# A change to a kernel

A Trainium2 kernel in raw Bass. Each change is traced through the code before it is run; then its result is given, and at the end why.

## The inputs

From the reference program:

~~~python
kernel_name = 'mk_lm_tower_d1_tok_ids1024_r4_e8c4a8'
~~~

The reference program's inputs, by name, type and shape:

~~~text
x: int32 [1, 2048]
L0_tok_weight: float32 [32000, 256]
L0_attn_w_cq: float32 [256, 96]
L0_attn_g_qnorm: float32 [96]
L0_attn_w_dq_nope: float32 [96, 512]
L0_attn_w_dq_rope: float32 [96, 1024]
L0_attn_w_ckv: float32 [256, 32]
L0_attn_g_kvnorm: float32 [32]
L0_attn_w_dk_nope: float32 [32, 512]
L0_attn_w_dv: float32 [32, 512]
L0_attn_w_krope: float32 [256, 64]
L0_attn_w_imp: float32 [256, 1]
L0_attn_w_selk: float32 [256, 1536]
L0_attn_w_selv: float32 [256, 512]
L0_attn_w_wink: float32 [256, 1536]
L0_attn_w_winv: float32 [256, 512]
L0_attn_w_gate: float32 [256, 3]
L0_attn_w_proj: float32 [512, 256]
L0_ffn_router_w: float32 [8, 256]
L0_ffn_w_gate: float32 [8, 512, 256]
L0_ffn_w_up: float32 [8, 512, 256]
L0_ffn_w_down: float32 [8, 256, 512]
~~~

## The kernel

This version passes the check below. Parts that the changes do not touch are left out, as marked.

~~~python
from contextlib import ExitStack
import concourse.bass as bass
from concourse import mybir
F32 = mybir.dt.float32
F32R = mybir.dt.float32r
BF16 = mybir.dt.bfloat16
I32 = mybir.dt.int32
ALU = mybir.AluOpType
ACT = mybir.ActivationFunctionType
AX = mybir.AxisListType
P = 128
T = 2048
C = 256
NT = T // P
KC = C // P
H = 16
NOPE, ROPE, HALF = 32, 64, 32
DQK = NOPE + ROPE
DV = 32
QL, KVL = 96, 32
KEEP = 64
# ... lines 22 to 24 left out
CH = 512
NJ = T // CH
WINDOW, SELECT, LATENT = 0, 1, 2
# ... lines 28 to 30 left out
E, F = 8, 512
# ... lines 32 to 39 left out
CQ0, CKV0, KR0, IMP0, GATE0, NS = 0, QL, QL + KVL, QL + KVL + ROPE, QL + KVL + ROPE + 1, QL + KVL + ROPE + 4
class Count:
    def __init__(self, eng, sem, base=0, after=None):
        self.eng, self.sem, self.base, self.n, self.after = eng, sem, base, 0, after
    def add(self, ins):
        self.n += 1
        return ins.then_inc(self.sem, 1)
# ... lines 47 to 60 left out
def embed(nc, g, a, x, weight):
# ... lines 62 to 67 left out
    with ExitStack() as ctx:
# ... lines 69 to 83 left out
        s = {k: ctx.enter_context(nc.semaphore("a_" + k)) for k in
             ("wq", "ws", "w", "wd", "wdhi", "wdlo", "whi", "idx", "gather", "act", "dve", "pe", "scale", "tern", "mean", "u", "h0st", "v", "const", "pre")}
        wst = [ctx.enter_context(nc.semaphore(f"a_wst{i}")) for i in range(3)]
        ld = [ctx.enter_context(nc.semaphore(f"a_w{i}")) for i in range(BUF)]
# ... lines 88 to 90 left out
        def _(sp):
            for n in range(NCHUNK):
# ... lines 93 to 96 left out
                if n == WEIGHTS_AT:
# ... lines 98 to 100 left out
                    for lo, w in ((CQ0, a["w_cq"]), (CKV0, a["w_ckv"]), (KR0, a["w_krope"]), (IMP0, a["w_imp"]), (GATE0, a["w_gate"])):
                        sp.dma_start(wsm[:, :, lo:lo + w.shape[1]], w.rearrange("(k p) n -> p k n", p=P)).then_inc(s["w"], 16)
                    sp.dma_start(wvw[:], a["w_winv"].rearrange("(k p) n -> p k n", p=P)).then_inc(s["w"], 16)
                    sp.dma_start(wd[QL:P, 0, :], a["w_dv"]).then_inc(s["wd"], 16)
                    sp.dma_start(wd[QL:P, 1, :], a["w_dk_nope"]).then_inc(s["wd"], 16)
            sp.dma_start(g.cos[:], a["cos4"]).then_inc(s["pre"], 16)
            sp.dma_start(g.sin[:], a["sin4"]).then_inc(s["pre"], 16)
            sp.dma_start(g.gains[:, 0:QL], a["g_qnorm"].rearrange("(o n) -> o n", o=1).to_broadcast([P, QL])).then_inc(s["pre"], 16)
            sp.dma_start(g.gains[:, QL:P], a["g_kvnorm"].rearrange("(o n) -> o n", o=1).to_broadcast([P, KVL])).then_inc(s["pre"], 16)
# ... lines 110 to 122 left out
        def _(pool):
# ... lines 124 to 155 left out
            nc.gpsimd.tensor_copy(g.wsm_hi[:], wsm[:]).then_inc(s["whi"], 1)
            nc.gpsimd.tensor_copy(g.wv_hi[:], wvw[:]).then_inc(s["whi"], 1)
            pool.wait_ge(s["whi"], 1)
            nc.gpsimd.tensor_tensor(g.wsm_lo[:], wsm[:], g.wsm_hi[:].bitcast(F32), ALU.subtract).then_inc(s["whi"], 1)
            pool.wait_ge(s["whi"], 2)
            nc.gpsimd.tensor_tensor(g.wv_lo[:], wvw[:], g.wv_hi[:].bitcast(F32), ALU.subtract).then_inc(s["whi"], 1)
# ... lines 162 to 175 left out
        def _(act):
            act.wait_ge(s["const"], 2)
            nc.scalar.activation(early[:], g.ones[:, 0:1], ACT.Sqrt)
            for n in range(NCHUNK):
# ... lines 180 to 184 left out
                if n == NCHUNK - 4:
                    act.wait_ge(s["wd"], 32)
                    nc.scalar.copy(g.wd_hi[QL:P], wd[QL:P]).then_inc(s["wdhi"], 1)
# ... lines 188 to 197 left out
        def _(dve):
            for n in range(NCHUNK):
# ... lines 200 to 202 left out
                if n == NCHUNK - 3:
                    dve.wait_ge(s["wdhi"], 1)
                    nc.vector.tensor_tensor(g.wd_lo[QL:P], wd[QL:P], g.wd_hi[QL:P].bitcast(F32), ALU.subtract).then_inc(s["wdlo"], 1)
# ... lines 206 to 225 left out
            def center(j):
                c = slice(4 * j, 4 * j + 4)
                dve.wait_ge(s["tern"], 4 * j + 4)
                nc.vector.tensor_scalar(mean[:, c], g.ksum[:, c], -1.0 / C, None, ALU.mult).then_inc(s["mean"], 1)
# ... lines 230 to 243 left out
def front_tasks():
    kw = [("kw", j, part) for j in range(NJ) for part in (1, 2)]
    kr = [("kr", j, n) for j in range(NJ) for n in range(2)]
    values = lambda b: [("v", b, t) for t in range(NT)]
    first = [("kw", j, 0) for j in range(NJ)]
    ranks = [("rank", c, 0) for c in range(NT)]
    second = merge(kw[:4] + [("lt", j, 0) for j in range(NJ)] + kr + kw[4:], values(WINDOW))
    half = len(second) // 2
    second = second[:half] + merge(second[half:], ranks[:EARLY])
    third = merge(ranks[EARLY:] + [None] * 4, [("q", j, part) for j in range(NJ) for part in range(3)] + [None] * 4,
                  [("kn", m, j) for m in range(NG) for j in range(NJ)] + values(LATENT))
    return first + second + [t for t in third if t]
TASKS = front_tasks()
# ... lines 257 to 268 left out
MADE = [o for t in TASKS for o in products(t)]
MN = {o: n for n, o in enumerate(MADE)}
NO = 3
# ... lines 272 to 274 left out
MAKE_NO = {o: sum(maker(u) == maker(o) for u in MADE[:n + 1]) for n, o in enumerate(MADE)}
TURNS = [t for t in TASKS if t[0] == "kr" and t[2] == 1 or t[0] in ("q", "kw") and t[2] == 2]
TURN_NO = {t: n for n, t in enumerate(TURNS)}
def project(nc, g, a):
    with ExitStack() as ctx:
        tile = lambda n, s, d=F32: ctx.enter_context(nc.sbuf_tensor(n, s, d))
        uT = tile("uT", [P, KC, T], F32R)
        lat_hi, lat_lo = tile("lat_hi", [P, T], F32R), tile("lat_lo", [P, T], F32R)
        cos, sin, cos_a, sin_a = g.cos, g.sin, tile("cos_a", [P, T]), tile("sin_a", [P, T])
        row = tile("row_all", [P, T])
        sm = tile("sm", [P, NT, NS])
# ... lines 286 to 289 left out
        less = tile("less", [P, 2, T], BF16)
        equal = tile("equal", [P, 2, P], BF16)
        turned = tile("turned0", [P, 4, CH])
        full = tile("full0", [P, NO, CH])
        st_hi, st_lo = tile("st_hi0", [P, NO, CH], F32R), tile("st_lo0", [P, NO, CH], F32R)
        values = g.scratch[:].rearrange("p n (h t d) -> p n h t d", h=H, d=DV)
        bank = [ctx.enter_context(nc.psum_tensor(f"b_ps{i}", [P, CH], F32)) for i in range(8)]
# ... lines 297 to 303 stand in the diff
        def turn_done(eng, n):
            if n >= 0:
                last = products(TURNS[n])[-1]
                eng.wait_ge(s["full_pool"], MAKE_NO[last])
        def full_free(eng, n):
            if n >= NO:
                eng.wait_ge(s["low"], n - NO + 1)
# ... lines 311 to 313 left out
        def _(sp):
            def row_trip(n):
# ... lines 316 to 321 left out
                sp.dma_start(row[:], g.row_dram[n:n + 1, :].to_broadcast([P, T])).then_inc(s[f"row{n}_in"], 16)
            def store(o):
                (kind, i, j), r = o
                n = MN[o]
                sp.wait_ge(s["low"], n + 1)
                for h, half in enumerate((st_hi, st_lo)):
                    if kind == "kn":
                        dst = g.kn_dram[h, i * P:(i + 1) * P, j * CH:(j + 1) * CH]
                    elif kind == "kr":
                        dst = g.kr_dram[h, :, i * CH:(i + 1) * CH]
                    else:
                        dst = (g.q_dram if kind == "q" else g.kw_dram)[h, 0, r, :, i * CH:(i + 1) * CH]
                    sp.dma_start(dst, half[0:rows_of(o), n % NO, :].bitcast(F32)).then_inc(s[f"st{n % NO}"], 16)
# ... lines 335 to 341 stand in the diff
                sp.dma_start(g.ut_dram[j], uT[:, :, j * CH:(j + 1) * CH].bitcast(F32)).then_inc(s["ust"], 16)
            row_trip(1)
            for j in range(NJ):
                for n, tab in enumerate((cos_a, sin_a)):
                    sp.dma_start(g.tab_dram[j, :, n * CH:(n + 1) * CH], tab[:, j * CH:(j + 1) * CH]).then_inc(s["tst"], 16)
            for n, t in enumerate(TASKS):
                if n >= 2:
                    for o in products(TASKS[n - 2]):
                        store(o)
                if t == ("q", 0, 0):
                    sp.wait_ge(s["llo"], NJ)
                    for j in range(NJ):
                        for i, half in enumerate((lat_hi, lat_lo)):
                            sp.dma_start(g.lat_dram[j, :, i * CH:(i + 1) * CH], half[0:QL, j * CH:(j + 1) * CH].bitcast(F32)).then_inc(s["lst"], 16)
                before = TASKS[n - 1]
                if n and before[0] == "v" and before[2] % 8 == 7:
                    store_values(before[1], before[2] // 8)
            for t in TASKS[-2:]:
                for o in products(t):
                    store(o)
            if TASKS[-1][0] == "v":
                store_values(LATENT, 1)
# ... lines 364 to 373 stand in the diff
            nc.gpsimd.tensor_tensor(sin_a[:], sin[:], row[:], ALU.mult).then_inc(s["ca"], 1)
            nc.gpsimd.tensor_tensor(cos_a[:], cos[:], row[:], ALU.mult).then_inc(s["ca"], 1)
            lowered = 0
            def lower(upto):
                for n in range(lowered, upto):
                    r = rows_of(MADE[n])
                    pool.wait_ge(s["up"], n + 1)
                    nc.gpsimd.tensor_tensor(st_lo[0:r, n % NO, :], full[0:r, n % NO, :], st_hi[0:r, n % NO, :].bitcast(F32), ALU.subtract).then_inc(s["low"], 1)
# ... lines 382 to 384 left out
            for t in TASKS:
                lowered = lower(behind.pop(0))
                if t in TURN_NO:
# ... lines 388 to 392 left out
                    for o, (x, y, op) in zip(products(t), sums):
                        n, r = MN[o], rows_of(o)
                        full_free(pool, n)
                        nc.gpsimd.tensor_tensor(full[0:r, n % NO, :], turned[0:r, x, :], turned[0:r, y, :], op).then_inc(s["full_pool"], 1)
                made += len(products(t))
                behind.append(made)
            lowered = lower(len(MADE))
            pool.wait_ge(s["low"], len(MADE))
        @block.tensor
        def _(pe):
# ... lines 403 to 413 left out
            for t in range(NT):
                if t >= 2:
                    pe.wait_ge(s["smev"], t - 1)
                for kc in range(KC):
                    for w in (g.wsm_hi, g.wsm_lo):
                        last = nc.tensor.matmul(bank[4 + t % 2][:, 0:NS], uT[:, kc, t * P:(t + 1) * P], w[:, kc, :],
                                                start=(kc == 0 and w is g.wsm_hi), stop=(kc == KC - 1 and w is g.wsm_lo))
# ... lines 421 to 437 left out
            def ring_task(t):
# ... lines 439 to 464 left out
                elif kind == "v":
                    pe.wait_ge(s["llo"], NJ)
                    for m, (l, w) in enumerate(((lat_hi, g.wd_hi), (lat_hi, g.wd_lo), (lat_lo, g.wd_hi))):
                        last = nc.tensor.matmul(b[:], l[QL:P, j * P:(j + 1) * P], w[QL:P, 0, :], start=(m == 0), stop=(m == 2))
                elif kind == "kn":
                    pe.wait_ge(s["llo"], NJ)
                    for m, (w, l) in enumerate(((g.wd_hi, lat_hi), (g.wd_hi, lat_lo), (g.wd_lo, lat_hi))):
                        last = nc.tensor.matmul(b[:], w[QL:P, 1, i * P:(i + 1) * P], l[QL:P, j * CH:(j + 1) * CH], start=(m == 0), stop=(m == 2))
                else:
                    pe.wait_ge(s["llo"], NJ)
                    cols = slice(j * P, (j + 1) * P)
                    c = slice(i * CH, (i + 1) * CH)
                    for m, (w, l) in enumerate(((0, lat_hi), (0, lat_lo), (1, lat_hi))):
                        last = nc.tensor.matmul(b[:], g.wq0[:, w, cols], l[0:QL, c], start=(m == 0), stop=(m == 2))
# ... lines 479 to 486 left out
        def _(act):
# ... lines 488 to 496 left out
            for t in range(NT):
                act.wait_ge(s["sm"], t + 1)
                nc.scalar.activation(sm[:, t, :], bank[4 + t % 2][:, 0:NS], ACT.Copy, scale=g.rstd[:, t:t + 1]).then_inc(s["smev"], 1)
            raised = 0
            def raise_up(upto):
                for n in range(raised, upto):
                    o = MADE[n]
                    r = rows_of(o)
                    if n >= NO:
                        act.wait_ge(s[f"st{n % NO}"], 32 * (n // NO))
                    act.wait_ge(s[maker(o)], MAKE_NO[o])
                    nc.scalar.copy(st_hi[0:r, n % NO, :], full[0:r, n % NO, :]).then_inc(s["up"], 1)
                return max(raised, upto)
            made = 0
            for n, t in enumerate(TASKS):
                kind, i, j = t
                if n == 3:
                    act.wait_ge(s["ls"], 1)
                    nc.scalar.activation(ss[:], ss[:], ACT.Sqrt).then_inc(s["lrt"], 1)
                b = bank[TN[t] % RING] if t in TN else None
                if kind == "v":
# ... lines 518 to 524 stand in the diff
                    x_done(act, t)
                    nc.scalar.copy(lat_hi[:, i * CH:(i + 1) * CH], b[:]).then_inc(s["lhi"], 1)
                elif READ_BY.get(t) == "x_act":
                    o = MN[t, 0]
                    x_done(act, t)
                    full_free(act, o)
                    nc.scalar.copy(full[:, o % NO, :], b[:]).then_inc(s["x_act"], 1)
# ... lines 532 to 535 left out
            raised = raise_up(len(MADE))
        @block.vector
        def _(dve):
# ... lines 539 to 542 left out
            v.add(nc.vector.scalar_tensor_tensor(var[:], var[:], -1.0 / C, g.nonzero[:], ALU.mult, ALU.add))
            v.wait()
            v.add(nc.vector.tensor_scalar(var[:], var[:], inv2[:, 0:1], 1.0 / C, ALU.mult, ALU.mult))
# ... lines 546 to 572 left out
            def latent_sums():
                v.add(nc.vector.tensor_tensor(square, sm[:, :, 0:P], sm[:, :, 0:P], ALU.mult))
                v.wait()
                v.add(nc.vector.tensor_reduce(ss[:, 0, :], square[:, :, 0:QL], axis=AX.X, op=ALU.add))
                v.add(nc.vector.tensor_reduce(ss[:, 1, :], square[:, :, QL:P], axis=AX.X, op=ALU.add))
                v.wait()
                v.add(nc.vector.tensor_scalar(ss[:, 0, :], ss[:, 0, :], 1.0 / QL, 1e-6, ALU.mult, ALU.add))
                v.add(nc.vector.tensor_scalar(ss[:, 1, :], ss[:, 1, :], 1.0 / KVL, 1e-6, ALU.mult, ALU.add))
                v.wait()
                dve.sem_inc(s["ls"], 1)
            def latents():
# ... lines 584 to 589 left out
                nc.vector.tensor_tensor(sm[:, :, 0:P], sm[:, :, 0:P], g.gains[:].unsqueeze(1).to_broadcast([P, NT, P]), ALU.mult).then_inc(s["lat"], 1)
            def compare(c):
# ... lines 592 to 600 left out
                v.add(nc.vector.scalar_tensor_tensor(equal[:, k, :], row[:, n:n + P], sc, g.strict[:], ALU.is_equal, ALU.mult))
# ... lines 602 to 604 left out
            for n, t in enumerate(TASKS):
                kind, i, j = t
                c = slice(i * CH, (i + 1) * CH)
# ... lines 608 to 613 left out
                elif kind == "kw" and j == 0:
# ... lines 615 to 618 left out
                    nc.vector.tensor_tensor(full[:, o % NO, :], b[:], row[:, c], ALU.mult).then_inc(s["x_dve"], 1)
                    dve.wait_ge(s["x_dve"], READ_NO[t])
                    dve.sem_inc(s["full_dve"], 1)
                elif kind in ("kw", "q") and j:
                    cs, sn = (cos, sin) if kind == "q" else (cos_a, sin_a)
# ... lines 624 to 633 left out
                elif kind == "kr":
# ... lines 635 to 637 left out
                    nc.vector.tensor_tensor(turned[0:ROPE, j, :], b[0:ROPE, :], (cos, sin)[j][0:ROPE, c], ALU.mult).then_inc(s["x_dve"], 1)
# ... lines 639 to 648 left out
            v.add(nc.vector.tensor_scalar(g.gates[:], bank[6][:, 0:3], 1.0 / T, None, ALU.mult))
            dve.wait_ge(s["rank"], NT)
            v.add(nc.vector.tensor_copy(g.ranks[:], bank[7][:, 0:NT]))
            v.wait()
def select(nc, g, a):
    with ExitStack() as ctx:
        tile = lambda n, s, d=F32: ctx.enter_context(nc.sbuf_tensor(n, s, d))
# ... lines 656 to 662 stand in the diff
        wk = tile("wselk", [P, KC, H * DQK])
        wv = tile("wselv", [P, KC, H * DV])
        ktm = tile("ks_tok", [KEEP, H, DQK])
        krt = tile("ks_rot", [KEEP, H, DQK])
        kt1, kt2 = tile("ks_t1", [KEEP, H, HALF]), tile("ks_t2", [KEEP, H, HALF])
        kt3, kt4 = tile("ks_t3", [KEEP, H, HALF]), tile("ks_t4", [KEEP, H, HALF])
        ck, sk = tile("ck", [KEEP, HALF]), tile("sk", [KEEP, HALF])
# ... lines 670 to 677 left out
        bank = [ctx.enter_context(nc.psum_tensor(f"s_ps{i}", [P, CH], F32)) for i in range(8)]
        s = {k: nc.alloc_semaphore("s_" + k) for k in
             ("w", "t", "p", "v", "flag", "run", "pos", "hot", "sel", "selc", "selr", "ks", "ks_read", "rope", "kt", "khi", "klo", "vsc", "vone", "st", "ge", "gx", "c1",
              "q", "kw", "low", "m", "m_read", "part", "nm", "turn", "turn_c", "rows", "ones")}
# ... lines 682 to 685 left out
        def _(sp):
            sp.dma_start(wk[:], a["w_selk"].rearrange("(k p) n -> p k n", p=P)).then_inc(s["w"], 16)
            sp.dma_start(wv[:], a["w_selv"].rearrange("(k p) n -> p k n", p=P)).then_inc(s["w"], 16)
            for n, (half, dram, sem) in enumerate(((q_hi, g.q_dram[0], "q"), (kw_hi, g.kw_dram[0], "kw"), (q_lo, g.q_dram[1], "low"), (kw_lo, g.kw_dram[1], "low"))):
                for r in range(3):
                    row = (0, NOPE, NOPE + HALF)[r]
                    sp.dma_start(half[row:row + NOPE, :].bitcast(F32), dram[0, r, 0:NOPE, :]).then_inc(s[sem], 16)
                if n == 1:
                    sp.dma_start(ck[:], a["cos_tok"]).then_inc(s["t"], 16)
                    sp.dma_start(sk[:], a["sin_tok"]).then_inc(s["t"], 16)
            sp.wait_ge(s["khi"], 4)
            sp.wait_ge(s["c1"], 4)
            sp.dma_start(g.ks_dram[:, 0:QA, :].rearrange("h r k -> r h k"), khi[:].bitcast(F32)).then_inc(s["st"], 16)
            sp.wait_ge(s["klo"], 4)
            sp.dma_start(g.ks_dram[:, QA:QA + DQK, :].rearrange("h r k -> r h k"), klo[:].bitcast(F32)).then_inc(s["st"], 16)
            sp.wait_ge(s["turn_c"], 1)
# ... lines 702 to 707 stand in the diff
        @block.gpsimd
        def _(pool):
            nc.gpsimd.memset(part[:], -3.0e38).then_inc(s["part"], 1)
            nc.gpsimd.memset(zero[:], 0.0).then_inc(s["p"], 1)
            pool.wait_ge(s["part"], 1)
            pool.wait_ge(s["p"], 1)
# ... lines 714 to 719 left out
            c1.add(nc.gpsimd.tensor_copy(khi[DQK:QA, :, :].rearrange("r h k -> r (h k)"),
                                         g.onehot[DQK:QA, SELECT:SELECT + 1].to_broadcast([NB, H * P])))
# ... lines 722 to 724 left out
            c1.add(nc.gpsimd.tensor_copy(kw_hi[DQK:QA, :], g.onehot[DQK:QA, WINDOW:WINDOW + 1].to_broadcast([NB, T])))
            c1.wait()
        @block.tensor
        def _(pe):
# ... lines 729 to 742 left out
                    ins.then_inc(s["m"], 1)
                    n += 1
                return n
            pe.wait_ge(s["flag"], 1)
            nc.tensor.matmul(bank[0][:, 0:NT], g.strict[:], flag[:], start=True, stop=False)
            pe.wait_ge(s["run"], 1)
# ... lines 749 to 755 stand in the diff
            for t in range(NT):
                last = nc.tensor.matmul(bank[0][0:KEEP, NT:NT + 1], hot[:, t, :].bitcast(F32), g.rstd[:, t:t + 1], start=(t == 0), stop=(t == NT - 1))
            last.then_inc(s["sel"], 1)
            pe.wait_ge(s["w"], 32)
            pe.wait_ge(s["selc"], 1)
            for n in range(4):
                for kc in range(KC):
                    w = wk[:, kc, n * CH:(n + 1) * CH] if n < 3 else wv[:, kc, :]
                    last = nc.tensor.matmul(bank[(3, 4, 5, 2)[n]][0:KEEP, :], selT[:, kc, :], w, start=(kc == 0), stop=(kc == KC - 1))
# ... lines 765 to 767 left out
            for h in range(H):
                last = nc.tensor.transpose(bank[h // 8][0:DQK, (h % 8) * KEEP:(h % 8 + 1) * KEEP], krt[:, h, :], g.ident[0:KEEP, 0:KEEP])
# ... lines 770 to 772 left out
            for n in range(2):
                pe.wait_ge(s["ks_read"], 3)
                for r in range(8):
                    last = nc.tensor.matmul(bank[3 + n][:, r * KEEP:(r + 1) * KEEP], q_hi[0:DQK, (8 * n + r) * P:(8 * n + r + 1) * P],
                                            khi[0:DQK, 0, 0:KEEP], start=True, stop=True)
# ... lines 778 to 781 left out
        def _(act):
# ... lines 783 to 786 left out
            for r in range(0, P, KEEP):
                nc.scalar.activation(vs[r:r + KEEP], bank[2][0:KEEP, :].rearrange("p (h d) -> p h d", h=H), ACT.Copy, scale=sel_rstd[:, 0:1]).then_inc(s["vsc"], 1)
# ... lines 789 to 792 left out
            for n in range(2):
                for r in range(0, P, KEEP):
                    nc.scalar.copy(khi[0:DQK, 8 * n:8 * n + 8, r:r + KEEP], bank[n][0:DQK, :].rearrange("p (h k) -> p h k", h=8)).then_inc(s["khi"], 1)
        @block.vector
        def _(dve):
# ... lines 798 to 807 left out
                return n
            nc.vector.tensor_scalar(flag[:], g.ranks[:], float(KEEP), None, ALU.is_lt).then_inc(s["flag"], 1)
            dve.wait_ge(s["flag"], 1)
            dve.wait_ge(s["p"], 1)
            v.add(nc.vector.tensor_tensor_scan(run[:], flag[:], zero[:], 0.0, ALU.add, ALU.add))
            v.wait()
            nc.vector.tensor_tensor(run[:], run[:], flag[:], ALU.subtract).then_inc(s["run"], 1)
# ... lines 815 to 825 stand in the diff
            v.wait()
            v.add(nc.vector.tensor_scalar(g.gates[:], gm[:, 2:5], gm[:, 5:6], None, ALU.mult))
            dve.wait_ge(s["sel"], 1)
            v.add(nc.vector.tensor_copy(selT[:, 0, :], bank[1][:, 0:KEEP]))
            nc.vector.tensor_copy(selT[:, 1, :], bank[2][:, 0:KEEP]).then_inc(s["selc"], 1)
            dve.wait_ge(s["sel"], 2)
            nc.vector.tensor_copy(sel_rstd[:], bank[0][0:KEEP, NT:NT + 1]).then_inc(s["selr"], 1)
            v.wait()
            dve.wait_ge(s["selr"], 1)
            for n in range(4):
                if n < 3:
                    dve.wait_ge(s["ks"], n + 1)
                    nc.vector.tensor_scalar(ktm[:].rearrange("p h d -> p (h d)")[:, n * CH:(n + 1) * CH], bank[3 + n][0:KEEP, :], sel_rstd[:, 0:1], None,
# ... lines 839 to 843 left out
            cb = ck[:].unsqueeze(1).to_broadcast([KEEP, H, HALF])
            sbc = sk[:].unsqueeze(1).to_broadcast([KEEP, H, HALF])
# ... lines 846 to 855 left out
            half = (done + len(maxima)) // 2
            done = maxima_of(done, half)
            for n in range(2):
                dve.wait_ge(s["khi"], 2 * n + 2)
                for r in range(0, P, KEEP):
                    nc.vector.tensor_tensor(klo[:, 8 * n:8 * n + 8, r:r + KEEP], bank[n][0:DQK, :].rearrange("p (h k) -> p h k", h=8),
                                            khi[0:DQK, 8 * n:8 * n + 8, r:r + KEEP].bitcast(F32), ALU.subtract).then_inc(s["klo"], 1)
# ... lines 863 to 865 left out
            for n in range(2):
                dve.wait_ge(s["m"], len(maxima) + n + 1)
                v.add(nc.vector.tensor_reduce(nm[:, NT + 8 * n:NT + 8 * n + 8], bank[3 + n][:].rearrange("p (q k) -> p q k", k=KEEP),
# ... lines 869 to 902 left out
    bank, before = {}, {}
# ... lines 904 to 906 left out
        bank[o], before[o] = n, owner[n]
# ... lines 908 to 944 left out
NO = 3
# ... lines 946 to 959 left out
def attend(nc, g, a):
    with ExitStack() as ctx:
# ... lines 962 to 988 left out
        s = {k: ctx.enter_context(nc.semaphore("h_" + k)) for k in
# ... lines 990 to 1047 left out
        def _(sp):
# ... lines 1049 to 1060 left out
            def load_kw(h, n):
# ... lines 1062 to 1064 left out
                half = (kw_hi[h % 2], kw_lo)[n]
# ... lines 1066 to 1068 left out
            def load_k1(h):
                if h >= 1:
                    wait_unit(sp, "scores", h - 1, LAST_UNIT[LATENT])
                for n, half in enumerate((k1_hi, k1_lo)):
                    sp.dma_start(half[0:NOPE, :].bitcast(F32), g.kn_dram[n, h * NOPE:(h + 1) * NOPE, :]).then_inc(s["k1"], 16)
# ... lines 1074 to 1085 left out
            def load_kw_inputs(n):
# ... lines 1087 to 1091 left out
                sp.dma_start(in_t[:, 4, :], g.row_dram[0:1, j * CH:(j + 1) * CH].to_broadcast([P, CH])).then_inc(s["in_kw"], 16)
# ... lines 1093 to 1100 left out
            def store_out(gr, j, what, part):
                n = OUTS[("out", gr, what, j, part)]
                sp.wait_ge(s["up"], n + 1)
                low_done(sp, n)
                dram = g.q_dram if what == "q" else g.kw_dram
                for i, half in enumerate((st_hi, st_lo)):
                    sp.dma_start(dram[i, gr, part, :, j * CH:(j + 1) * CH], half[:, n % NO, :].bitcast(F32)).then_inc(s[f"st{n % NO}"], 16)
            def outputs_stored(gr):
                last = 24 * gr
                for n in range(NO):
                    sp.wait_ge(s[f"st{n}"], 32 * len(range(n, last, NO)))
# ... lines 1112 to 1116 left out
            def store_sums(h, br):
                sp.wait_ge(s["s_read"], read_count(ORDER[br], NJ - 1, h))
                dst = g.sums_dram[h % 2, br].rearrange("(jj two c) -> two jj c", jj=2, c=CH)
                for r in range(2):
                    sp.dma_start(dst[r:r + 1], low_sum[64 * r + DV:64 * r + DV + 1, low_slot(ORDER[br])]).then_inc(s[f"low{low_slot(ORDER[br])}"], 16)
# ... lines 1122 to 1130 left out
            def load_weight(h):
# ... lines 1132 to 1135 left out
                for j in range(NJ):
                    sp.dma_start(weight[j * DV:(j + 1) * DV], src[j:j + 1].to_broadcast([DV, 3, CH])).then_inc(s["weight"], 16)
# ... lines 1138 to 1142 left out
            for n, half in enumerate((k1_hi, k1_lo)):
                sp.dma_start(half[NOPE:DQK, :].bitcast(F32), g.kr_dram[n]).then_inc(s["k1r"], 16)
# ... lines 1145 to 1215 left out
        def turn_sum(pool, t, r):
            if t[0] == "prep" and t[4] == 2:
# ... lines 1218 to 1222 left out
                nc.gpsimd.tensor_tensor(full[:, n % NO, :], turned[:, x, :], turned[:, y, :], op).then_inc(s["back"], 1)
        def turn_low(pool, t, part):
            if t[0] == "prep" and t[4] == (2 if part else 0) and (part or t[2] == "kw"):
                n = out_number(t, part)
                pool.wait_ge(s["up"], n + 1)
                nc.gpsimd.tensor_tensor(st_lo[:, n % NO, :], full[:, n % NO, :], st_hi[:, n % NO, :].bitcast(F32), ALU.subtract).then_inc(s["low_pool"], 1)
        def lower(eng, h, i):
            c, low = width(i)
# ... lines 1231 to 1240 left out
        def _(pool):
            def split_low(h):
                raw, up = vals[LATENT][:, :, 2 * DV:3 * DV], vals[LATENT][:, :, DV:2 * DV]
                pool.wait_ge(s["v_up"], split_number(h, LATENT))
                nc.gpsimd.tensor_tensor(raw, raw.bitcast(F32), up.bitcast(F32), ALU.subtract).then_inc(s["v_low_l"], 1)
# ... lines 1246 to 1262 left out
        def round_up(act, t, part):
            if t[0] == "prep" and t[4] == (2 if part else 0):
                n = out_number(t, part)
                if n >= NO:
                    act.wait_ge(s[f"st{n % NO}"], 32 * (n // NO))
# ... lines 1268 to 1276 left out
                nc.scalar.copy(st_hi[:, n % NO, :], src).then_inc(s["up"], 1)
        @block.scalar
        def _(act):
# ... lines 1280 to 1291 left out
            for h in range(H):
                for i in range(NU):
# ... lines 1294 to 1297 left out
                    c, low = width(i)
# ... lines 1299 to 1306 left out
                    nc.scalar.activation(prob[low:P, i % NPROB, c:CH], ps_s[i % 3][low:P, c:CH], ACT.Exp, scale=SCALE).then_inc(s["p_full"], 1)
# ... lines 1308 to 1319 left out
        def three(out, hi, lo, xhi, xlo, mid=None, rows=None):
# ... lines 1321 to 1388 left out
        def pe_values(pe, h, i):
# ... lines 1390 to 1400 left out
            c, low = width(i)
# ... lines 1402 to 1419 left out
        def dve_task(dve, t):
# ... lines 1421 to 1449 left out
            else:
# ... lines 1451 to 1456 left out
                if part == 0:
                    o = out_number(t, 0)
                    if what == "q":
                        dve.wait_ge(s["up"], o + 1)
                        nc.vector.tensor_tensor(st_lo[:, o % NO, :], bank[:], st_hi[:, o % NO, :].bitcast(F32), ALU.subtract).then_inc(s["low_dve"], 1)
                        low_done(dve, o)
                        dve.sem_inc(s["x_read"], 1)
                    else:
                        full_free(dve, o)
                        nc.vector.tensor_tensor(full[:, o % NO, :], bank[:], tab[:, 4, :], ALU.mult).then_inc(s["x_read"], 1)
                        dve.wait_ge(s["x_read"], n + 1)
                        dve.sem_inc(s["full"], 1)
                else:
                    k = 0 if what == "q" else 2
                    cos, sin = tab[:, k, :], tab[:, k + 1, :]
                    x = batch(t)
                    if part == 1:
# ... lines 1474 to 1476 left out
                        nc.vector.tensor_tensor(turned[:, 1, :], bank[:], sin, ALU.mult).then_inc(s["x_read"], 1)
                    else:
                        nc.vector.tensor_tensor(turned[:, 2, :], bank[:], sin, ALU.mult)
                        nc.vector.tensor_tensor(turned[:, 3, :], bank[:], cos, ALU.mult).then_inc(s["x_read"], 1)
# ... lines 1481 to 1516 left out
        def _(dve):
            def split_low(h):
                raw, up = vals[WINDOW][:, :, 2 * DV:3 * DV], vals[WINDOW][:, :, DV:2 * DV]
                dve.wait_ge(s["v_up"], split_number(h, WINDOW))
                nc.vector.tensor_tensor(raw, raw.bitcast(F32), up.bitcast(F32), ALU.subtract).then_inc(s["v_low_w"], 1)
            for b in range(NB):
                r = ORDER.index(b)
                nc.vector.tensor_copy(gates[:, r, :], g.gates[:, GATE[b]:GATE[b] + 1].to_broadcast([P, NT])).then_inc(s["gset"], 1)
            for half, b in ((k1_hi, LATENT), (kw_hi[1], WINDOW)):
                nc.vector.tensor_copy(half[DQK:QA, :], g.onehot[DQK:QA, b:b + 1].to_broadcast([NB, T])).then_inc(s["ones"], 1)
# ... lines 1527 to 1567 left out
def mix(nc, g, a, out):
    with ExitStack() as ctx:
# ... lines 1570 to 1587 left out
        hot = tile("hot12", [P, 2, NT, E])
# ... lines 1589 to 1607 left out
        bank = [ctx.enter_context(nc.psum_tensor(f"m_ps{i}", [P, CH], F32)) for i in range(8)]
        s = {k: ctx.enter_context(nc.semaphore("m_" + k)) for k in
# ... lines 1610 to 1613 left out
        def _(sp):
# ... lines 1615 to 1624 left out
            sp.dma_start(g.x2_dram[T:T + P, :], zrow[:]).then_inc(s["x2st"], 16)
# ... lines 1626 to 1637 left out
        def _(pool):
# ... lines 1639 to 1691 left out
            pool.wait_ge(s["slots"], 1)
# ... lines 1693 to 1791 left out
        def _(dve):
# ... lines 1793 to 1795 left out
            def residual(t):
# ... lines 1797 to 1799 left out
                nc.vector.scalar_tensor_tensor(h1[:, t, :], h0[:, t, :], g.inv[:, 0:1], bank[2 + t % 2][:, 0:C], ALU.mult, ALU.add).then_inc(s["h1"], 1)
# ... lines 1801 to 1859 left out
            def gate(scores, m, best, n):
# ... lines 1861 to 1865 left out
                nc.vector.tensor_tensor(best, sc["tie"][:], wide(top["t"][:]), ALU.is_equal).then_inc(s["best"], 1)
# ... lines 1867 to 1878 left out
            nc.vector.tensor_tensor(both[:], em(hot[:, 0]), em(hot[:, 1]), ALU.add).then_inc(s["both"], 1)
# ... lines 1880 to 1907 left out
            for q in range(4):
                n = slice(8 * q, 8 * q + 8)
                nc.vector.tensor_tensor(ohb[:, n, :], iota_b[:].unsqueeze(1).to_broadcast([P, 8, P]),
                                        sb[:, n].unsqueeze(2).to_broadcast([P, 8, P]), ALU.is_equal).then_inc(s["ohb"], 1)
# ... lines 1912 to 1920 left out
            nc.vector.tensor_copy(g.slot_tok[:], idf[:]).then_inc(s["slots"], 1)
# ... lines 1922 to 1926 left out
            dve.wait_ge(s["slots"], 1)
            dve.wait_ge(s["tiles"], 1)
def experts(nc, g, a, out):
    with ExitStack() as ctx:
# ... lines 1931 to 1933 left out
        wt = [[tile(f"wt{i}_{n}", [P, 6, CH], F32R) for n in ("hi", "lo")] for i in range(2)]
        xt = [[tile(f"xt{i}_{n}", [P, KC, TOK], F32R) for n in ("hi", "lo")] for i in range(2)]
# ... lines 1936 to 1943 left out
        s = {k: ctx.enter_context(nc.semaphore("e_" + k)) for k in
# ... lines 1945 to 1958 left out
        def _(pool):
# ... lines 1960 to 1971 left out
            for i in range(NTL):
                for f in range(FB):
                    n = FB * i + f
                    pool.wait_ge(s["hi"], n + 1)
                    nc.gpsimd.tensor_tensor(h_lo[:, i % 2, f, :], hm[:, n % 2, :], h_hi[:, i % 2, f, :].bitcast(F32), ALU.subtract).then_inc(s["lo"], 1)
# ... lines 1977 to 1984 left out
        def _(pe):
# ... lines 1986 to 1993 left out
            def gate_up(i):
                hi, lo = wt[i % 2]
# ... lines 1996 to 2011 left out
            def down(i):
                hi, lo = wt[i % 2]
                pe.wait_ge(s["lo"], FB * (i + 1))
# ... lines 2015 to 2031 left out
        def _(act):
# ... lines 2033 to 2046 left out
            def upper_h(i, f):
# ... lines 2048 to 2051 left out
                nc.scalar.copy(h_hi[:, i % 2, f, :], hm[:, n % 2, :]).then_inc(s["hi"], 1)
            def weigh(i):
                for q in range(HT):
# ... lines 2055 to 2058 left out
                    nc.scalar.activation(yw[:, i % 2, q, :], ps_y[q][:, 0:C], ACT.Copy, scale=g.slot_w[:, n:n + 1]).then_inc(s["yw"], 1)
# ... lines 2060 to 2084 left out
        def _(dve):
# ... lines 2086 to 2098 left out
            for i in range(NTL):
                for f in range(FB):
# ... lines 2101 to 2105 left out
                    if n >= 2:
                        dve.wait_ge(s["lo"], n - 1)
# ... lines 2108 to 2116 left out
def layer(nc, a, out):
    g = Tiles()
    scratch = lambda n, *s: nc.dram_tensor(n + "_scratch", list(s), F32).ap()
    g.h0_dram, g.row_dram = scratch("h0", P, NT * C), scratch("row", 2, T)
    g.wq_dram, g.wkw_dram = scratch("wq", NG, QL, 2 * 3 * P), scratch("wkw", NG, P, 2 * KC * 3 * P)
    g.ut_dram, g.lat_dram, g.tab_dram = scratch("ut", NJ, P, KC, CH), scratch("lat", NJ, QL, 2 * CH), scratch("tab", NJ, P, 2 * CH)
    g.q_dram, g.kw_dram = scratch("q", 2, NG, 3, P, T), scratch("kw", 2, NG, 3, P, T)
    g.kn_dram, g.kr_dram = scratch("kn", 2, H * NOPE, T), scratch("kr", 2, ROPE, T)
    g.v_dram, g.ks_dram = scratch("v", 2, H, P, NT * DV), scratch("ks", H, QA + DQK, P)
    g.sums_dram, g.inv_dram = scratch("sums", 2, 3, T), scratch("inv", 2, 3, T)
    g.x2_dram = scratch("x2", T + P, C)
    g.o_dram = scratch("o", H, P, CH)
    with ExitStack() as ctx:
        tile = lambda n, s, d=F32: ctx.enter_context(nc.sbuf_tensor(n, s, d))
        g.ident, g.ones = tile("ident", [P, P]), tile("ones", [P, P])
        g.ident16, g.mask_qk, g.mask_kq = tile("ident16", [P, P], BF16), tile("mask_qk", [P, P], BF16), tile("mask_kq", [P, P], BF16)
        g.gates, g.onehot, g.inv = tile("gates", [P, 3]), tile("onehot", [QA, NB]), tile("inv", [P, 1])
        g.before = tile("before", [P, CH], BF16)
        with ExitStack() as mid:
            with ExitStack() as front:
                tile = lambda n, s, d=F32: front.enter_context(nc.sbuf_tensor(n, s, d))
# ... lines 2138 to 2151 stand in the diff
                g.v_one = mid.enter_context(nc.sbuf_tensor("v_one", [P, H, P], F32R, side="right"))
                g.head0 = mid.enter_context(nc.sbuf_tensor("head_first", [P, 4, T], F32R, side="right"))
                with nc.cleanup_on_exit():
                    select(nc, g, a)
            attend(nc, g, a)
        g.tile_e = ctx.enter_context(nc.sbuf_tensor("tile_e", [P, NTL], I32))
        g.slot_tok = ctx.enter_context(nc.sbuf_tensor("slot_tok", [P, NCOL], I32))
        g.slot_w = ctx.enter_context(nc.sbuf_tensor("slot_w", [P, NCOL], F32))
        g.raw = [ctx.enter_context(nc.sbuf_tensor(f"raw{i}", [P, 6, CH], F32)) for i in range(2)]
        g.xg = [ctx.enter_context(nc.sbuf_tensor(f"xg{i}", [P, TOK // P, C], F32)) for i in range(2)]
        g.raw_in = [ctx.enter_context(nc.semaphore(f"raw_in{i}")) for i in range(2)]
        g.xg_in = [ctx.enter_context(nc.semaphore(f"xg_in{i}")) for i in range(2)]
# ... lines 2164 to 2172 left out
_OUTS = [((1, T, C), "float32")]
def rope_tables():
    import numpy as np
    f = (np.float32(1.0) / np.power(np.float32(10000.0), np.arange(0, ROPE, 2, dtype=np.float32) / np.float32(ROPE))).astype(np.float32)
    angle = np.outer(np.arange(T, dtype=np.float32), f).astype(np.float32)
    c, s = np.cos(angle), np.sin(angle)
    return {"cos4": np.tile(c.T, (4, 1)), "sin4": np.tile(s.T, (4, 1)), "cos_tok": c[:KEEP].copy(), "sin_tok": s[:KEEP].copy()}
# ... lines 2180 to 2186 left out
def expert_layout(gate, up, down):
    import numpy as np
    rows = lambda w: np.asarray(w).transpose(0, 2, 1).reshape(E, KC, P, F).transpose(0, 2, 1, 3).reshape(E, P, KC * F)
    cols = np.asarray(down).transpose(0, 2, 1).reshape(E, FB, P, C).transpose(0, 2, 1, 3).reshape(E, P, FB * C)
    return {"experts_w": np.concatenate([rows(gate), rows(up), cols], axis=2)}
# ... lines 2192 to 2210 left out
~~~

## The check

Each version is built for the chip and then run in the instruction-level simulator with its race detector on. The run must end, and the outputs must be finite and agree with the reference within bounds. A version can fail by a data race, a semaphore race, a deadlock, NaN or inf, wrong values, a read of memory that it has not written, or a refusal by the build. The simulator fills memory that was never written with NaN and refuses most reads of bytes that still belong to an earlier tile. The race detector takes semaphore waits and drains, with what follows from them, as order. Queue order serves between TensorE's matmuls and transposes, except in the row-tile case below; on another engine it does not order a compute instruction's write after an earlier compute instruction's read, whatever the distance. It also counts as data races, when nothing orders them, two engines on one PSUM bank and 32-partition quadrant, reads included; two matmuls from different row tiles of one tiling mode into one bank and quadrant; and two Pool instructions in which different Q7 cores both read or both write the same 16 partitions, the cores being counted from each operand's start partition. A wait on an engine's compute instruction covers its earlier compute instructions. Most reads of SBUF or PSUM bytes last written under another tensor's name are refused, padding included.

## Change 1, to the kernel above

~~~diff
--- before.py
+++ after.py
@@ -297,7 +297,7 @@
         s = {k: nc.alloc_semaphore("b_" + k) for k in
              ("var", "std", "rt", "rstd", "tr", "ut", "turn_r", "turn_c", "row0", "row1", "row0_in", "row1_in", "sm", "smev", "imp", "ca", "rot", "gt",
               "ls", "lrt", "lat", "lhi", "llo", "v", "x", "x_act", "x_dve", "less", "rank", "turn", "full_act", "full_dve", "full_pool",
-              "up", "low", "st0", "st1", "st2", "ust", "tst", "lst", "vst0", "vst1", "ranks")}
+              "up", "low", "st0", "st1", "st2", "ust", "tst", "lst", "ranks")}
         block = ctx.enter_context(nc.Block())
         def x_done(eng, t):
             eng.wait_ge(s["x"], TN[t] + 1)
@@ -335,7 +335,7 @@
             def store_values(b, half):
                 sp.wait_ge(s["x_act"], READ_NO["v", b, 8 * half + 7])
                 sp.dma_start(g.v_dram[1 if b == WINDOW else 0, :, :, half * 8 * DV:(half + 1) * 8 * DV].rearrange("h p n -> p h n"),
-                             values[:, half].rearrange("p h t d -> p h (t d)")).then_inc(s[f"vst{half}"], 16)
+                             values[:, half].rearrange("p h t d -> p h (t d)")).then_inc(g.v_stored[half], 16)
             row_trip(0)
             sp.wait_ge(s["ut"], 8)
             for j in range(NJ):
@@ -364,10 +364,6 @@
             sp.wait_ge(s["ust"], 16 * NJ)
             sp.wait_ge(s["tst"], 32 * NJ)
             sp.wait_ge(s["lst"], 32 * NJ)
-            for n in range(2):
-                sp.wait_ge(s[f"vst{n}"], 32)
-            for n in range(NO):
-                sp.wait_ge(s[f"st{n}"], 32 * len(range(n, len(MADE), NO)))
         @block.gpsimd
         def _(pool):
             pool.wait_ge(s["row0_in"], 16)
@@ -518,7 +514,7 @@
                     half = j // 8
                     x_done(act, t)
                     if i == LATENT and j % 8 == 0:
-                        act.wait_ge(s[f"vst{half}"], 16)
+                        act.wait_ge(g.v_stored[half], 16)
                     nc.scalar.activation(values[:, half, :, j % 8, :], b[:].rearrange("p (h d) -> p h d", h=H), ACT.Copy,
                                          scale=g.rstd[:, j:j + 1] if i == WINDOW else 1.0).then_inc(s["x_act"], 1)
                 elif kind == "lt":
@@ -656,7 +652,7 @@
         flag = tile("flag", [P, NT])
         run = tile("flag_run", [P, NT])
         zero = tile("zero16", [P, NT])
-        pos = tile("pos", [P, NT])
+        pos, slots1 = tile("pos", [P, NT]), tile("slots_one", [P, KEEP])
         hot = tile("hot", [P, NT, KEEP], F32R)
         sel_rstd = tile("sel_rstd", [KEEP, 1])
         selT = tile("selT", [P, KC, KEEP])
@@ -702,6 +698,8 @@
             for r, b in enumerate((WINDOW, SELECT)):
                 sp.dma_start(q_hi[DQK + b:DQK + b + 1, :].bitcast(F32).rearrange("o (t q) -> o t q", q=P),
                              nm_t[r * NT:(r + 1) * NT, :].bitcast(F32)).then_inc(s["rows"], 16)
+            for n in range(2):
+                sp.wait_ge(g.v_stored[n], 32)
             sp.wait_ge(s["low"], 96)
             sp.wait_ge(s["rows"], 32)
             sp.wait_ge(s["st"], 32)
@@ -749,7 +747,7 @@
             nc.tensor.matmul(bank[0][:, 0:NT], g.ones[:], run[:], start=False, stop=True).then_inc(s["pos"], 1)
             done = max_products(done, early)
             for t in range(NT):
-                pe.wait_ge(s["hot"], t + 1)
+                pe.wait_ge(s["hot"], 2 * t // NT + 1)
                 for kc in range(KC):
                     last = nc.tensor.matmul(bank[1 + kc][:, 0:KEEP], g.U[:, t, kc * P:(kc + 1) * P], hot[:, t, :], start=(t == 0), stop=(t == NT - 1))
             last.then_inc(s["sel"], 1)
@@ -815,11 +813,14 @@
             v.add(nc.vector.tensor_reduce(gm[:, 0:1], g.gates[:], axis=AX.X, op=ALU.max))
             v.wait()
             nc.vector.tensor_scalar(gm[:, 0:1], gm[:, 0:1], -1.0, None, ALU.mult).then_inc(s["ge"], 1)
+            v.add(nc.vector.tensor_scalar(slots1[:], g.slots[:], 1.0, None, ALU.add))
             dve.wait_ge(s["pos"], 1)
-            v.add(nc.vector.tensor_copy(pos[:], bank[0][:, 0:NT]))
+            v.add(nc.vector.scalar_tensor_tensor(pos[:], bank[0][:, 0:NT], 1.0, flag[:], ALU.add, ALU.mult))
             v.wait()
-            for t in range(NT):
-                nc.vector.tensor_scalar(hot[:, t, :], g.slots[:], pos[:, t:t + 1], flag[:, t:t + 1], ALU.is_equal, ALU.mult).then_inc(s["hot"], 1)
+            for n in range(2):
+                c = slice(n * NT // 2, (n + 1) * NT // 2)
+                nc.vector.tensor_tensor(hot[:, c, :], slots1[:].unsqueeze(1).to_broadcast([P, NT // 2, KEEP]),
+                                        pos[:, c].unsqueeze(2).to_broadcast([P, NT // 2, KEEP]), ALU.is_equal).then_inc(s["hot"], 1)
             done = maxima_of(done, early)
             dve.wait_ge(s["gx"], 1)
             v.add(nc.vector.reciprocal(gm[:, 5:6], gm[:, 1:2]))
@@ -2138,14 +2139,16 @@
                 g.rstd, g.imp, g.ranks = (tile(n, [P, NT]) for n in ("rstd", "imp", "ranks"))
                 g.ksum, g.nonzero = tile("ksum", [P, NT]), tile("nonzero", [P, NT])
                 g.strict, g.slots, g.ones16 = tile("strict", [P, P]), tile("slots", [P, KEEP]), tile("ones16", [P, 1], BF16)
-                g.gains, g.cos, g.sin = tile("gains", [P, QL + KVL]), tile("cos", [P, T]), tile("sin", [P, T])
-                g.wsm_hi, g.wsm_lo = (tile("wsm_" + n, [P, KC, NS], F32R) for n in ("hi", "lo"))
-                g.wv_hi, g.wv_lo = (tile("wv_" + n, [P, KC, CH], F32R) for n in ("hi", "lo"))
-                g.wd_hi, g.wd_lo = (tile("wd_" + n, [P, 2, CH], F32R) for n in ("hi", "lo"))
-                g.wq0, g.wkw0 = tile("wq_first", [QL, 2, 3 * P], F32R), tile("wkw_first", [P, 2, KC, 3 * P], F32R)
                 g.U = tile("U", [P, NT, C], F32R)
+                g.scratch = tile("scratch", [P, 2, NT * C])
+                g.v_stored = [front.enter_context(nc.semaphore(f"v_stored{n}")) for n in range(2)]
                 with ExitStack() as small:
-                    g.scratch = small.enter_context(nc.sbuf_tensor("scratch", [P, 2, NT * C], F32, side="right"))
+                    tile = lambda n, s, d=F32: small.enter_context(nc.sbuf_tensor(n, s, d))
+                    g.gains, g.cos, g.sin = tile("gains", [P, QL + KVL]), tile("cos", [P, T]), tile("sin", [P, T])
+                    g.wsm_hi, g.wsm_lo = (tile("wsm_" + n, [P, KC, NS], F32R) for n in ("hi", "lo"))
+                    g.wv_hi, g.wv_lo = (tile("wv_" + n, [P, KC, CH], F32R) for n in ("hi", "lo"))
+                    g.wd_hi, g.wd_lo = (tile("wd_" + n, [P, 2, CH], F32R) for n in ("hi", "lo"))
+                    g.wq0, g.wkw0 = tile("wq_first", [QL, 2, 3 * P], F32R), tile("wkw_first", [P, 2, KC, 3 * P], F32R)
                     embed(nc, g, a, a["x"], a["tok_weight"])
                     with nc.cleanup_on_exit():
                         project(nc, g, a)
~~~

### Trace

1. The hunks, in order.
- Semaphore list of `project`: `vst0`, `vst1` dropped; `st0..st2` stay.
- `store_values`: the increment moves to `g.v_stored[half]`.
- End of the SP stream: the `vst` waits (32 each) and the `st{n}` waits are both removed.
- ACT `v` task: waits on `g.v_stored[half]` at 16.
- `select` tiles: new `slots1` [P, 64].
- `select` SP: waits `g.v_stored[n]` at 32.
- PE: the `hot` wait becomes `2 * t // NT + 1`.
- DVE: `slots1`, `pos = (bank0 + 1) * flag`, and two `is_equal` instructions replace sixteen.
- `layer`: `U` and `scratch` live in `front`, `v_stored` is created there, and gains, cos, sin, wsm, wv, wd, wq0 and wkw0 move into `small`.

2. Values. `store_values(WINDOW, half)` raises `v_stored[half]` to 16 and the LATENT one raises it to 32. ACT waits for 16 before its first LATENT write (j = 0 and j = 8). The LATENT store itself waits on `x_act`, which follows that ACT wait, so the two DMAs are never in flight on one semaphore together. `wait_ge(..., 16)` has one meaning. `select` waits for 32 on each before its SP stream ends. That handshake holds.

3. Does `scratch` stay intact while the LATENT store still reads it during `select`? It is now allocated from `front`, which outlives `project`, and `v_one` and `head0` are separate allocations made while it lives. No `select` tile takes its bytes. The semaphore is entered in `front`, not allocated inside `cleanup_on_exit`, so it survives the cleanup after `project`.

4. Space. Moved into `small`: 512 + 16384 + 3136 + 8192 + 8192 + 3072 + 6144 = 45632 bytes per partition. `scratch` is 32768 bytes. During embed and project the total is unchanged. During `select` it changes by +32768 + 256 − 45632, a decrease. Do printed `select` lines still read a moved tile? They use `g.rstd`, `g.U`, `g.strict`, `g.slots`, `g.ones`, `g.ident`, `g.ranks`, `g.gates` and `g.onehot`, none of them moved into `small`. The omitted lines cannot be checked.

5. One-hot arithmetic. `g.slots` is compared with positions from 0, so `slots1` holds 1..64 given slots 0..63. A selected token with position p has `pos = p + 1` and matches one slot. An unselected one has 0 and matches none. Integers this small are exact in fp32. `slots1` and `pos` are written before `v.wait()`, and the `is_equal` instructions come after it. `bank[0]` is the only PSUM input of the `scalar_tensor_tensor`, `flag` is in SBUF, and the dtypes are fp32 in and F32R out as before.

6. PE waits on `hot`. t = 0: 0 // 16 + 1 = 1. t = 7: 14 // 16 + 1 = 1. t = 8: 16 // 16 + 1 = 2. t = 15: 30 // 16 + 1 = 2. The first instruction writes columns 0..7 and the second 8..15, so each read follows its write. The later matmuls with `g.rstd` read `hot` on the same PE stream after the wait for 2.

7. The removed waits, listed. `vst` at 32 is replaced by the `v_stored` wait in `select`. `st{n}` at `32 * len(range(n, len(MADE), NO))` is replaced by no printed line. What else waits on those? ACT has `act.wait_ge(s[f"st{n % NO}"], 32 * (n // NO))` in `raise_up`. For n = 3 this asks for 32 on `st0`, the stores of output 0. For the last output N−1 (N = `len(MADE)`) it asks for the stores of output N−4. So every output up to N−4 is covered, and the stores of N−3, N−2 and N−1 are waited on by nobody: three slots with two DMAs each.

8. Could another wait imply them? The remaining final SP waits are `ust`, `tst` and `lst`, all for other DMAs. Pool's last wait, `low` at N, does not order the completion of the stores. The Trainium skill's DMA page says that issue order on one engine's queue does not give completion order, and that only the full increment shows the data has landed. A wait on the `lst` DMAs therefore says nothing about the final stores. `store_values(LATENT, 1)` is tracked only in `select`, too late to give an order before `project` ends.

9. What follows the unfinished stores? `s` comes from `nc.alloc_semaphore("b_" + k)` under `with nc.cleanup_on_exit(): project(...)`. Leaving it clears the `b_` semaphores for reuse. SP's drain covers instructions of SP, and the increments of these stores arrive by themselves later. Each of `st0..st2` still owes up to 32 from its last two DMAs. The clear is then not ordered with those increments, and a late +16 can land in a semaphore that `select` has allocated again under an `s_` name. The body of the cleanup is not printed, but keeping `v_stored` outside it fits with its clearing what lies inside.

10. Data consequences. `st_hi` and `st_lo` are freed when `project` ends, while the last DMAs still read them, and `select` allocates `wk`, `wv` and others in the released space. SP issues the loads of `wk` and `wv` without a wait. Its loads of `g.q_dram` and `g.kw_dram` also take no wait on `st`. Whether the last three outputs are `q` or `kn` depends on `merge`, which is left out, but the SBUF reuse would be a data race either way, and both lie after the cleanup.

11. Weighing. The one-hot rewrite, the `v_stored` handshake and the new layout hold. The removal of the `st` waits leaves six DMAs in flight across the semaphore cleanup. The clear of `st0..st2` comes first in program order, and the overlap in SBUF or DRAM comes with `select`'s first loads. The forecast is a semaphore race at the end of `project`, with a data race as the nearest alternative.

Verdict before the run: it fails with a semaphore race (chance of passing: 6 in 100).

### Result

The version failed with a semaphore race.

~~~text
SemaphoreRace: Pool (I-2312) clears semaphore 164:b_st0 from 480 to 0 but is not ordered after these increments of it, which may then land after it:
  SP (I-641) (incremented it to 464)
  SP (I-642) (incremented it to 480)
~~~

## Trying a fix

Steps 7 and 9 found it. The message's `b_st0` is `st0`; 464 and 480 are SP's two increments for the fifteenth output of that slot (32 * 15 = 480). Pool clears it unordered after both. `st1` and `st2` lost the same final wait, so all three need it back before the cleanup.

~~~diff
--- before.py
+++ after.py
@@ -365,4 +365,6 @@
             sp.wait_ge(s["tst"], 32 * NJ)
             sp.wait_ge(s["lst"], 32 * NJ)
+            for n in range(NO):
+                sp.wait_ge(s[f"st{n}"], 32 * len(range(n, len(MADE), NO)))
         @block.gpsimd
         def _(pool):
~~~

SP now waits for the full count of each slot before `project` ends, so the clear and the reuse of `st_hi` and `st_lo` follow every store. The counts are those of the passing kernel, and all stores are issued before the waits, so no deadlock arises. The `v_stored` waits stay in `select`. The remaining risk is a hidden fault there: a left-out line that reads a moved tile, or the new place of `scratch`. A pass is likely. Chance of passing: 90 in 100.

The patched version passed the check.

The pass confirms that the three restored `st` waits end the race, in the simulator only, since the patched version was not run on a chip. The patch cures the fault. It gives up only the change's removal of those waits, so the last stores have landed before SP's part of `project` ends. Moving them into `select`, as for `v_stored`, would also need longer-lived semaphores and safe `st_hi` and `st_lo` bytes. No hunk was tested alone.

## Why change 1 failed

The deciding rule is the check's: a clear must be ordered after every earlier increment of the semaphore. The Trainium skill's DMA page adds that only the full increment shows that a DMA has landed, and that DMAs need not complete in issue order. Before the change, SP's closing loop over `NO` waited for each slot's full count. A chip is exposed too: a late increment can survive the clear.

The trace in hindsight. The forecast was right. Step 7 decided it: it listed the removed `st` waits and showed that `raise_up` covers outputs only up to N−4, leaving six DMAs. Step 8 rightly refused to infer their completion from `lst` or `low`, and step 9 placed the clear. On `st0`, `raise_up` asks for 448 at most, by step 7's arithmetic. The 45632 bytes of step 4 and the `hot` waits of 1 and 2 in step 6 also recount.

Step 9 inferred the cleanup's clearing; the message confirms that `b_st0` is cleared, on Pool, but not which code emits the clear. Step 10's reuse of the `st_hi` and `st_lo` bytes rested on unprinted placement, and no run showed it; the restored waits end those DMAs before SP finishes. The patched version's pass shows no fault in the simulator from `v_stored`, the new layout or the one-hot rewrite, taken together.

To carry over. When a change removes end-of-phase waits on DMA semaphores that a cleanup will clear, compare each semaphore's final count with the highest value still waited for. Slot-reuse waits in a ring leave the last DMAs of every slot uncovered.
